# A change to a kernel

A Trainium2 kernel in raw Bass. Each change is traced through the code before it is run; then its result is given, and at the end why.

## The inputs

From the reference program:

~~~python
kernel_name = 'mk_perceiver_d1_seqx_r4_887c45'
~~~

The reference program's inputs, by name, type and shape:

~~~text
x: float32 [16, 64, 1024]
ctx_1024: float32 [16, 1601, 256]
mask_SxS2_ff0: float32 [64, 1601]
L0_attn_w_gate: float32 [2752, 1024]
L0_attn_w_up: float32 [2752, 1024]
L0_attn_w_down: float32 [1024, 2752]
L0_ffn_router_w: float32 [8, 1024]
L0_ffn_router_b: float32 [8]
L0_ffn_A: float32 [8, 16, 1024]
L0_ffn_Bm: float32 [8, 1024, 16]
~~~

## The kernel

This version passes the check below. Parts that the changes do not touch are left out, as marked.

~~~python
from contextlib import ExitStack
import numpy as np
import concourse.bass as bass
import concourse.mybir as mybir
F32 = mybir.dt.float32
F32R = mybir.dt.float32r
BF16 = mybir.dt.bfloat16
I32 = mybir.dt.int32
ALU = mybir.AluOpType
ACT = mybir.ActivationFunctionType
AX = mybir.AxisListType
B, S, D = 16, 64, 1024
T, HD = 1601, 32
NH, NG = 32, 8
I = 2752
# ... lines 16 to 18 left out
P = 128
TILES = TOK // P
DK = D // P
EPS = 1e-5
# ... lines 23 to 26 left out
TC = (T + P - 1) // P
TLAST = T - (TC - 1) * P
HALF_G = NG // 2
# ... lines 30 to 46 left out
    def sb(name, shape, dt):
        return ctx.enter_context(nc.sbuf_tensor(f"{phase}_{name}", shape, dt))
    def ps(name, shape):
        return ctx.enter_context(nc.psum_tensor(f"{phase}_{name}", shape, F32))
    def sem(name):
        sems.append(nc.alloc_semaphore(f"{phase}_{name}"))
        return sems[-1]
    return sb, ps, sem
class LayerNorm:
    def __init__(self, nc, ctx, name):
        sem = places(nc, ctx, name)[2]
        self.stats = ctx.enter_context(nc.sbuf_tensor(name + "_stats", [P, 2, 6], F32))
        self.mv = ctx.enter_context(nc.sbuf_tensor(name + "_mv", [P, 2], F32))
        self.sd = ctx.enter_context(nc.sbuf_tensor(name + "_sd", [P, 1], F32))
        self.rs = ctx.enter_context(nc.sbuf_tensor(name + "_rs", [P, 1], F32))
        self.steps_done = sem("steps_done")
        self.var_ready = sem("var_ready")
        self.sd_ready = sem("sd_ready")
    STEPS = 4
    def vector(self, dve, x, out, n, gain, out_ready, halves=None):
        for h in range(2):
            last = dve.bn_stats(self.stats[:, h, :], x[:, h * 512:(h + 1) * 512])
        last.then_inc(self.steps_done, 1)
        dve.wait_ge(self.steps_done, n * self.STEPS + 1)
        dve.bn_aggr(self.mv[:, :], self.stats[:, :, :]).then_inc(self.steps_done, 1)
        dve.wait_ge(self.steps_done, n * self.STEPS + 2)
        dve.tensor_scalar(self.mv[:, 1:2], self.mv[:, 1:2], EPS, None, ALU.add).then_inc(self.var_ready, 1)
        dve.wait_ge(self.sd_ready, n + 1)
        dve.reciprocal(self.rs[:, :], self.sd[:, :]).then_inc(self.steps_done, 1)
        dve.wait_ge(self.steps_done, n * self.STEPS + 3)
        dve.tensor_scalar(self.rs[:, :], self.rs[:, :], gain, None, ALU.mult).then_inc(self.steps_done, 1)
        dve.wait_ge(self.steps_done, n * self.STEPS + 4)
        for to, of in halves or [(out, x)]:
            last = dve.tensor_scalar(to, of, self.mv[:, 0:1], self.rs[:, 0:1], ALU.subtract, ALU.mult)
        last.then_inc(out_ready, 1)
    def scalar(self, act, n):
        act.wait_ge(self.var_ready, n + 1)
        act.activation(self.sd[:, :], self.mv[:, 1:2], ACT.Sqrt).then_inc(self.sd_ready, 1)
def query_stacks(nc, x, qstack):
    with ExitStack() as ctx:
        sb, ps, sem = places(nc, ctx, "queries")
# ... lines 88 to 91 left out
        eye = sb("eye", [P, P], F32)
# ... lines 93 to 96 left out
        x_full = [sem(f"x_full{j}") for j in range(2)]
        q_ready = sem("q_ready")
        q3_ready = sem("q3_ready")
        turned = sem("turned")
# ... lines 101 to 105 left out
        def _(sp):
            def load_queries(t):
                sp.dma_start(xt[:, t % 2, :], x[t * P:(t + 1) * P, :]).then_inc(x_full[t % 2], 16)
            load_queries(0)
            load_queries(1)
            for t in range(TILES):
                if t + 2 < TILES:
                    sp.wait_ge(q_ready, t + 1)
# ... lines 114 to 125 left out
        def _(dve):
            def queries(t):
                j = t % 2
                dve.wait_ge(x_full[j], (t // 2 + 1) * 16)
                ln.vector(dve, xt[:, j, :], q[:, j, :], t, HD ** -0.5, q_ready)
                dve.wait_ge(q_ready, t + 1)
                if t >= 2:
                    dve.wait_ge(turned, (t - 1) * BLK)
                for r in range(3):
                    last = dve.tensor_copy(q3[:, j, :, r, :], q[:, j, :].rearrange("p (h d) -> p h d", d=HD))
                last.then_inc(q3_ready, 1)
# ... lines 137 to 148 left out
        def _(act):
            ln.scalar(act, 0)
            for t in range(TILES):
# ... lines 152 to 156 left out
                for n in range(BLK):
                    act.wait_ge(turned, t * BLK + n + 1)
# ... lines 159 to 163 left out
        def _(pe):
            pe.wait_ge(eye_ready, 2)
            for t in range(TILES):
                pe.wait_ge(q3_ready, t + 1)
                for n in range(BLK):
# ... lines 169 to 173 left out
                    last.then_inc(turned, 1)
def attention(nc, x, ctx_nat, ctx_t, mask, qstack, shifts, x1):
    with ExitStack() as ctx:
        sb, ps, sem = places(nc, ctx, "attn")
# ... lines 178 to 199 left out
        eye = sb("eye", [P, P], F32)
        ones = sb("ones", [P, T], F32)
        row_scores = ps("row_scores", [P, 2048])
        scores = ps("scores", [P, 2, 512])
        o_acc = ps("o_acc", [P, 512])
# ... lines 205 to 208 left out
        mask_full = sem("mask_full")
# ... lines 210 to 245 left out
        def load_vraw(sp, b, u):
            v = ctx_nat[bass.ds(b, 1), :, u * P:(u + 1) * P]
            sp.dma_start(vraw[:, u, 0:TC - 1, :],
                         v[:, 0:(TC - 1) * P].rearrange("o (c p) d -> p (o c) d", p=P)).then_inc(vraw_full[u], 16)
            sp.dma_start(vraw[0:TLAST, u, TC - 1, :],
                         v[:, (TC - 1) * P:T].rearrange("o p d -> (o p) d")).then_inc(vraw_full[u], 16)
# ... lines 252 to 267 left out
        def _(sp):
            for s in start_at_one:
                sp.sem_inc(s)
            for r in range(2):
                sp.dma_start(mask2[r * S:(r + 1) * S, :], mask).then_inc(mask_full, 16)
# ... lines 273 to 281 left out
            def unit(b, u, last):
# ... lines 283 to 288 left out
                if u == 0:
                    sp.wait_ge(x_added, b + 1)
                    sp.dma_start(xr[:, :], x[bass.ds(b * S, S), :]).then_inc(xr_full, 16)
                if not last:
                    sp.wait_ge(khi_done, n + 3)
                    sp.wait_ge(klo_done, n + 3)
                    sp.wait_ge(pv_done, n * STEPS + TC + 1)
# ... lines 296 to 301 left out
                if u == 1:
                    sp.wait_ge(x_added, b + 2)
                    sp.dma_start(x1[bass.ds(b * S, S), :], xo[:, :]).then_inc(x1_stored, 16)
# ... lines 305 to 311 left out
        def _(pool):
# ... lines 313 to 318 left out
            for r in range(2):
                pool.affine_select(out=v, in_=v, compare_op=ALU.not_equal, fill=1.0, base=-r * S,
                                   pattern=[[0, 512 // S], [-1, S]], channel_multiplier=1).then_inc(const_ready, 1)
                pool.wait_ge(const_ready, 4 + r)
            def split_low(n, u):
                pool.wait_ge(khi_done, n + 1)
                pool.tensor_tensor(klo[:, :], kraw[:, u, :], khi[:, :].bitcast(F32),
                                   ALU.subtract).then_inc(klo_done, 1)
            def augment(n, b, u):
# ... lines 328 to 332 left out
                pool.tensor_copy(vaug[0:TLAST, u, TC - 1, :, 0:HD], vr[0:TLAST, TC - 1]).then_inc(vaug_done, 1)
# ... lines 334 to 354 left out
        def _(dve):
            dve.memset(maxima[:, :], 0.0).then_inc(mask_hi, 1)
            dve.wait_ge(mask_full, 32)
            dve.tensor_copy(mask_split[:, :], mask2[:, :]).then_inc(mask_hi, 1)
            dve.wait_ge(const_ready, 5)
            for u in range(2):
                for g in range(HALF_G):
                    dve.tensor_copy(kstack[SPLIT:ROWS, u, g, 0:T], ones[SPLIT:ROWS, :]).then_inc(mask_hi, 1)
                dve.tensor_copy(kstack[:, u, :, T:TE], ones[0:ROWS, 0:HALF_G * (TE - T)].unsqueeze(2)).then_inc(mask_hi, 1)
            dve.tensor_copy(pick[:, :], pickf[:, :]).then_inc(mask_hi, 1)
            dve.wait_ge(mask_hi, 2)
            dve.tensor_tensor(mask_split[S:P, :], mask2[S:P, :], mask_split[S:P, :].bitcast(F32),
                              ALU.subtract).then_inc(mask_ready, 1)
# ... lines 368 to 370 left out
            def row_max(n, m):
# ... lines 372 to 375 left out
                dve.tensor_tensor_reduce(junk[:, :], row_scores[:, 0:T], mask2[:, :], 1.0, -FMAX,
                                         ALU.add, ALU.max, maxima[:, m:m + 1]).then_inc(max_done, 1)
            def negate(n, b, u):
# ... lines 379 to 382 left out
                dve.scalar_tensor_tensor(neg[:, 1, :], maxT[0:8, :], -1.0, neg[:, 0, :].bitcast(F32),
                                         ALU.mult, ALU.subtract).then_inc(neg_ready, 1)
            def normalise(n, b, u, p):
# ... lines 386 to 390 left out
                dve.reciprocal(rden[:, :], o[:, :, HD]).then_inc(rden_ready, 1)
# ... lines 392 to 399 left out
                if u == 1 and p == 1:
                    dve.wait_ge(o_normed, m + 2)
                    dve.wait_ge(xr_full, (b + 1) * 16)
                    dve.tensor_tensor(xo[:, :], xo[:, :], xr[:, :], ALU.add).then_inc(x_added, 1)
# ... lines 404 to 454 left out
        def _(pe):
# ... lines 456 to 467 left out
            def turn_maxima(n, outputs_turned):
# ... lines 469 to 472 left out
                pe.transpose(maxT, maxima[:, :], eye[:, :]).then_inc(maxT_ready, 1)
# ... lines 474 to 536 left out
def fast(nc, x, ctx_nat, ctx_t, mask, x1, w_gate, w_up_t, w_down, s, sk, u_t, router_wt, router_b, a_t, b_t, all_bad, out):
    with ExitStack() as ctx:
        sb, ps, sem = places(nc, ctx, "fast")
        BUFS = 2
        SLOTS = 3
        RING = 3
        PAIR_BUFS = 2
        HALF = 2 * 512
        PER = TC
        ASTEPS = B * PER
        UNITS = 2 * B
        LAST = TC // 2
# ... lines 549 to 557 left out
        row_most = sb("row_most", [S, 1], F32)
        row_inside = sb("row_inside", [S, 1], F32)
        rden = sb("rden", [P, TILES, 2, HALF_G, 2, 2], F32)
        den = sb("den", [P, TILES, 2, HALF_G, 2, 2], F32)
        inside = sb("inside", [P, TILES * NH], F32)
        outside = sb("outside", [P, 1], F32)
        ones = sb("ones", [P, HD], F32)
        eye = sb("eye", [P, P], F32)
        psum = ps("psum", [P, 8, 512])
# ... lines 567 to 573 stand in the diff
        AIM = float(KEEP_OUT + WINDOW - 1)
        PAIRS = TILES // 2
        HT = TILES // 2
# ... lines 577 to 604 left out
        KW, VW = 2 * T + 6, TC * NG * HD
        Z_HI, Z_LO = 0, ZW
        KEYS = [Z_LO, Z_LO + KW + VW + TILES * D]
        XRES = Z_LO + KW + VW
        WIDE = Z_LO + ZW
        THIN = WIDE + 5 * I
        MASK = KEYS[1] + KW + VW
        MASKED = MASK + TC * 4 * S
        XO = MASKED + SLOTS * HALF
# ... lines 614 to 630 left out
        xres = at("xres", XRES, [TILES, D])
        mask_t = at("mask_t", MASK, [TC, 4, S])
        masked = at("masked", MASKED, [SLOTS, HALF])
# ... lines 634 to 637 left out
        mask_s = probs[0:S, 0:1, :].rearrange("s r n -> s (r n)")[:, 0:T]
# ... lines 639 to 743 left out
        before = lambda gi: sum(len(g) for g in GROUPS[:gi])
        steps = [0]
        ones_ready = sem("ones_ready")
# ... lines 747 to 756 stand in the diff
        v_full = [sem(f"v_full{j}") for j in range(BUFS)]
        scores_ready = sem("scores_ready")
        mask_added = sem("mask_added")
# ... lines 760 to 771 left out
        def parts(p):
            if p < LAST:
                return [(0, 2 * p), (0, 2 * p + 1)]
# ... lines 775 to 780 stand in the diff
            return b * (PER - 1) + p - (1 if p > LAST else 0)
        block = ctx.enter_context(nc.Block())
        GATE_ABS_AT = {40: 0, 41: 1, 51: 2, 60: 3}
# ... lines 784 to 818 left out
        def load_v(sp, b):
            v = ctx_nat[b:b + 1]
            sp.dma_start(vraw[b % BUFS][:, 0:TC - 1, :],
                         v[:, 0:(TC - 1) * P].rearrange("o (c p) d -> p (o c) d", p=P)).then_inc(v_full[b % BUFS], 16)
            sp.dma_start(vraw[b % BUFS][0:TLAST, TC - 1, :],
                         v[:, (TC - 1) * P:T].rearrange("o p d -> (o p) d")).then_inc(v_full[b % BUFS], 16)
# ... lines 825 to 837 left out
        def _(sp):
# ... lines 839 to 882 left out
            def store_out(t):
                sp.wait_ge(out_added, t + 1)
                sp.dma_start(out[t * P:(t + 1) * P, :], xin[t][:, :]).then_inc(out_stored, 16)
# ... lines 886 to 897 stand in the diff
            for b in range(B):
                if b == 3:
                    load_gate(1)
                if b + BUFS < B:
# ... lines 902 to 904 left out
                    load_v(sp, b + BUFS)
# ... lines 906 to 948 left out
            for n in range(STEPS):
# ... lines 950 to 953 left out
                if n == MIX_W_AT:
                    sp.dma_start(bias[:, :], router_b.broadcast_to([P, E])).then_inc(mix_full, 16)
# ... lines 956 to 962 left out
        def _(pool):
            identity(pool, eye[:, :], eye_ready)
# ... lines 965 to 971 left out
            def scale_output(t):
                pool.wait_ge(rden_ready, t + 1)
                rows_of = xo[:, t % 2, :].rearrange("p (m d) -> p m d", d=HD)
                by = rden[:, t].rearrange("p u g q h -> p (u g q h)").unsqueeze(2).broadcast_to([P, NH, HD])
                pool.tensor_tensor(rows_of, rows_of, by, ALU.mult).then_inc(o_normed, 1)
            def add_residual(t):
                pool.wait_ge(o_normed, t + 1)
                pool.tensor_tensor(xres[:, t, :], xo[:, t % 2, :], xres[:, t, :], ALU.add).then_inc(x_added, 1)
            def add_pair(g):
# ... lines 981 to 987 left out
                pool.tensor_tensor(pair[:, n % PAIR_BUFS], both[:, :, 0, :], both[:, :, 1, :], ALU.add).then_inc(paired, 1)
            def split_first(part):
# ... lines 990 to 993 left out
                ks = slice(0, DK // 2) if part == 1 else slice(DK // 2, DK)
                pool.wait_ge(g_hi_done, 1)
# ... lines 996 to 1001 stand in the diff
                    split_first(g // PER)
                if g >= SCALE_AT and (g - SCALE_AT) % (2 * PER) == 0:
# ... lines 1004 to 1009 left out
            for n in range(1, LOADS):
# ... lines 1011 to 1015 left out
                pool.tensor_tensor(g_lo[j][:, :, :], g_raw[raw(n)][:, :, :], g_hi[j][:, :, :].bitcast(F32),
                                   ALU.subtract).then_inc(g_lo_done, 1)
            for f in range(IC):
# ... lines 1019 to 1024 left out
                pool.tensor_tensor(u_lo[j][:, :, 0:r], u_raw[j][:, :, 0:r], u_hi[j][:, :, 0:r].bitcast(F32),
                                   ALU.subtract).then_inc(u_lo_done, 1)
            for n in range(STEPS):
# ... lines 1028 to 1033 left out
                pool.tensor_copy(d_hi[j][0:r, :], d_raw[j][0:r, :]).then_inc(d_hi_done, 1)
                pool.wait_ge(d_hi_done, n + 1)
                pool.tensor_tensor(d_lo[j][0:r, :], d_raw[j][0:r, :], d_hi[j][0:r, :].bitcast(F32),
# ... lines 1037 to 1072 stand in the diff
                h = 2 * g + hp
                r = key_rows(p)
                dve.wait_ge(scores_ready, h + 1)
                if h >= SLOTS:
                    dve.wait_ge(exp_done, h + 1 - SLOTS)
                c0, c1 = (c for _, c in parts(p))
                if p == LAST:
                    m = mask_t[0:r, c0].rearrange("p k s -> p (k s)").unsqueeze(1).broadcast_to([r, 4, 256])
                    into = masked[0:r, h % SLOTS, :].rearrange("p (n q) -> p n q", n=4)
                    of = scores[0:r, h % SLOTS].rearrange("p h (c q) -> p (h c) q", c=2)
                else:
                    m = mask_t[0:r, c0:c1 + 1].rearrange("p c k s -> p (c k s)").unsqueeze(1).broadcast_to([r, 2, 512])
                    into = masked[0:r, h % SLOTS, :].rearrange("p (h n) -> p h n", h=2)
                    of = scores[0:r, h % SLOTS]
                dve.tensor_tensor(into, of, m, ALU.add).then_inc(mask_added, 1)
            def invert(t):
                dve.wait_ge(o_spread, 4 * t + 4)
                dve.reciprocal(rden[:, t], den[:, t]).then_inc(rden_ready, 1)
# ... lines 1091 to 1098 left out
            def normalise(t):
# ... lines 1100 to 1102 left out
                ln2.vector(dve, xres[:, t, :], zin[t], t, 1.0, z_ready)
            def take_z_low(t, h):
                dve.wait_ge(z_hi_done, 2 * t + h + 1)
                ks, ts = slice(4 * h, 4 * h + 4), slice(t * P, (t + 1) * P)
                dve.tensor_tensor(z_lo[:, ks, ts], bank[4 + h].rearrange("p (k t) -> p k t", t=P),
                                  z_hi[:, ks, ts].bitcast(F32), ALU.subtract).then_inc(z_lo_done, 1)
# ... lines 1109 to 1119 left out
            dve.tensor_scalar(inside[:, :], every, RDEN_LEAST, None, ALU.is_ge).then_inc(checked, 1)
            dve.wait_ge(checked, 1)
            dve.scalar_tensor_tensor(inside[:, :], every, RDEN_MOST, inside[:, :], ALU.is_le, ALU.mult).then_inc(checked, 1)
# ... lines 1123 to 1129 stand in the diff
            dve.wait_ge(checked, 5)
            def guess(p):
                dve.wait_ge(mag_ready, 2 * p + 2)
# ... lines 1133 to 1136 left out
            def search(p, r):
# ... lines 1138 to 1142 left out
                for t in (a,) if r < ROUNDS - 1 else (a, b):
                    done(dve.tensor_scalar(below[0], mag[t % MAGS], cut[:, r, t:t + 1], None, ALU.is_lt, ALU.add,
                                           accum_out=count[:, t:t + 1]))
                    dve.wait_ge(step, steps[0])
                if r == ROUNDS - 1:
                    done(dve.tensor_scalar(off[:, r, both], count[:, both], -AIM, None, ALU.add))
                    dve.wait_ge(step, steps[0])
                    return
                dve.tensor_scalar(off[:, r, a:a + 1], count[:, a:a + 1], -AIM, None, ALU.add)
                dve.wait_ge(summed, p * (ROUNDS - 1) + r + 1)
                done(dve.tensor_scalar(off[:, r, b:b + 1], count[:, b:b + 1], 0.5, I / 2 - AIM, ALU.mult, ALU.add))
# ... lines 1154 to 1157 left out
                else:
                    dve.tensor_tensor(db[:, :], cut[:, r, both], cut[:, r - 1, both], ALU.subtract)
                    done(dve.tensor_tensor(da[:, :], f, off[:, r - 1, both], ALU.subtract))
                    dve.wait_ge(step, steps[0])
                    done(dve.scalar_tensor_tensor(da[:, :], da[:, :], 0.0, da[:, :], ALU.is_equal, ALU.add))
                    dve.wait_ge(step, steps[0])
                    done(dve.reciprocal(da[:, :], da[:, :]))
# ... lines 1165 to 1172 left out
                dve.tensor_tensor(cut[:, r + 1, both], cut[:, r, both], da[:, :],
                                  ALU.subtract).then_inc(cut_ready, 1)
# ... lines 1175 to 1221 left out
            dve.tensor_tensor(bad[:, :], bad[:, :], outside[:, :], ALU.add).then_inc(bad_ready, 1)
# ... lines 1223 to 1232 left out
            def take_low(n):
# ... lines 1234 to 1238 left out
                dve.tensor_tensor(h_lo[n % HS][0:r, 0:w], t_h[n % 2][0:r, 0:w], h_hi[n % HS][0:r, 0:w].bitcast(F32),
                                  ALU.subtract).then_inc(h_lo_done, 1)
            def add_in(gi):
                dve.wait_ge(xin_full, 16 * before(gi + 1))
                dve.wait_ge(d_done, IC * (gi + 1))
                for i, t in enumerate(GROUPS[gi]):
                    for o in range(2):
                        dve.tensor_tensor(xin[t][:, o * 512:(o + 1) * 512], bank[2 * i + o][:, :],
                                          xin[t][:, o * 512:(o + 1) * 512], ALU.add).then_inc(added, 1)
# ... lines 1248 to 1257 left out
            def pick(p, r):
# ... lines 1259 to 1277 left out
                if r == 1:
                    dve.tensor_tensor(diff[:, ts], best2[:, 1, ts], best2[:, 0, ts], ALU.subtract).then_inc(gate_ready, 1)
# ... lines 1280 to 1301 left out
            def add_out(t):
                dve.wait_ge(mixed, t + 1)
                for o, b in enumerate(out_banks(t)):
                    last = dve.tensor_tensor(xin[t][:, o * 512:(o + 1) * 512], bank[b][:, :],
                                             xin[t][:, o * 512:(o + 1) * 512], ALU.add)
# ... lines 1307 to 1347 left out
            dve.wait_ge(bad_summed, 1)
            dve.tensor_copy(all_bad, bank[6][0:HD, 0:1]).then_inc(bad_copied, 1)
            add_out(7)
# ... lines 1351 to 1366 stand in the diff
                r = key_rows(p)
                act.wait_ge(mask_added, h + 1)
                if g >= RING and hp == 0:
                    act.wait_ge(pv_done, g + 1 - RING)
                    act.wait_ge(paired, pairs_before(g + 1 - RING))
                act.activation(probs[0:r, g % RING, hp * HALF:(hp + 1) * HALF], masked[0:r, h % SLOTS, :],
                               ACT.Exp).then_inc(exp_done, 1)
            def copy_output(n):
# ... lines 1375 to 1377 left out
                act.copy(od_sb[:, :], o_acc[:, n % 2, :]).then_inc(o_copied, 1)
            def spread_output(n):
# ... lines 1380 to 1384 left out
                out = xo[b2 * S:(b2 + 1) * S, t % 2, :].rearrange("s (u g q h d) -> s u h q g d", u=2, g=HALF_G, q=2, h=2)
                for h in range(2):
                    turned = o_acc[h * S:(h + 1) * S, u, 0:256].rearrange("p (q g d) -> p q g d", q=2, g=HALF_G)
                    act.copy(out[:, u, h], turned)
                for h in range(2):
# ... lines 1390 to 1396 stand in the diff
                for u, at in ((0, COPY0_AT), (1, COPY1_AT)):
                    if g >= at and (g - at) % PER == 0:
                        copy_output(2 * ((g - at) // PER) + u)
# ... lines 1400 to 1402 left out
            def take_z_high(t, h):
                act.wait_ge(z_turned, 2 * t + h + 1)
                act.copy(z_hi[:, 4 * h:4 * h + 4, t * P:(t + 1) * P],
# ... lines 1406 to 1412 left out
            def take_weights(n):
# ... lines 1414 to 1419 left out
                act.copy(g_hi[n % 2][:, :, :], g_raw[raw(n)][:, :, :]).then_inc(g_hi_done, 1)
# ... lines 1421 to 1474 left out
            for i in range(2 * IC):
# ... lines 1476 to 1479 left out
                act.copy(u_out[i % OUTS][0:rows(f), :], bank[i % 4][0:rows(f), :]).then_inc(u_copied, 1)
# ... lines 1481 to 1489 left out
            def take_high(n):
# ... lines 1491 to 1495 left out
                act.copy(h_hi[n % HS][0:r, 0:w], t_h[n % 2][0:r, 0:w]).then_inc(h_hi_done, 1)
            def take_zt(t):
                for q, b in enumerate(z_banks(t)):
# ... lines 1499 to 1501 left out
                    act.copy(zt[t % 2][:, 4 * q:4 * q + 4, :], bank[b][:, :].rearrange("p (k c) -> p k c", c=P)
# ... lines 1503 to 1507 left out
            def take_hwt(t):
# ... lines 1509 to 1511 left out
                act.copy(hwt[:, t % 2, :], bank[hw_bank(t)][:, 0:P]).then_inc(hwt_ready, 1)
# ... lines 1513 to 1536 left out
            take_hwt(6)
            take_hwt(7)
        @block.tensor
# ... lines 1540 to 1555 stand in the diff
                                        eye[0:S, 0:S])
                last.then_inc(mask_turned, 1)
            turn_queries(0)
            turn_mask()
# ... lines 1560 to 1572 stand in the diff
                            pe.wait_ge(mask_added, 2 * g + hp + 1 - SLOTS)
                        for h in (2 * hp, 2 * hp + 1):
                            q = slice(h * HD, (h + 1) * HD)
                            last = pe.matmul(scores[0:r, (2 * g + hp) % SLOTS, h % 2, i * 256:(i + 1) * 256],
# ... lines 1577 to 1579 left out
            def weigh(g):
# ... lines 1581 to 1585 left out
                for i, (u, c) in enumerate(parts(p)):
# ... lines 1587 to 1590 left out
                    for h in range(4):
                        q = slice(h * HD, (h + 1) * HD)
                        last = pe.matmul(o_acc[q, u, 0:256], vraw[b % BUFS][0:r, c, u * P + h * HD:u * P + (h + 1) * HD],
                                         probs[0:r, g % RING, (2 * h + i) * 256:(2 * h + i + 1) * 256],
                                         start=first, stop=final, skip_group_check=True)
                    if p == LAST:
                        for h in range(4):
                            last = pe.matmul(o_acc[h * HD:(h + 1) * HD, u, 256:512], ones[0:r, :],
# ... lines 1599 to 1601 left out
            def sum_up(g):
# ... lines 1603 to 1609 left out
                for h in range(4):
                    last = pe.matmul(o_acc[h * HD:(h + 1) * HD, u, 256:512], ones[:, :], pair[:, n % PAIR_BUFS, h, :],
# ... lines 1612 to 1731 left out
            def turn_hw(t):
# ... lines 1733 to 1745 left out
                pe.transpose(bank[hw_bank(t)][:, 0:P], hw[:, t % 2, :], eye[:, :]).then_inc(hw_turned, 1)
# ... lines 1747 to 1795 left out
def transposed_split(nc, x1, z_hi, z_lo):
    with ExitStack() as ctx:
        sb, ps, sem = places(nc, ctx, "z")
        xt = sb("xt2", [P, TILES, D], F32)
        z = sb("z", [P, 2, D], F32)
        eye = sb("eye", [P, P], F32)
# ... lines 1802 to 1804 left out
        x_full = [sem(f"x2_full{t}") for t in range(TILES)]
        z_ready = sem("z_ready")
        turned = sem("z_turned")
# ... lines 1808 to 1811 left out
        def _(sp):
            for t in range(TILES):
                sp.dma_start(xt[:, t, :], x1[t * P:(t + 1) * P, :]).then_inc(x_full[t], 16)
# ... lines 1815 to 1818 left out
        def _(dve):
            def normalise(t):
                dve.wait_ge(x_full[t], 16)
                if t >= 2:
                    dve.wait_ge(turned, 2 * (t - 1))
                ln.vector(dve, xt[:, t, :], z[:, t % 2, :], t, 1.0, z_ready)
            normalise(0)
            for t in range(TILES):
                if t + 1 < TILES:
                    normalise(t + 1)
                for h in range(2):
                    dve.wait_ge(hi_done, 2 * t + h + 1)
                    ks, ts = slice(4 * h, 4 * h + 4), slice(t * P, (t + 1) * P)
                    dve.tensor_tensor(z_lo[:, ks, ts], bank[(2 * t + h) % 4][:, :, :], z_hi[:, ks, ts].bitcast(F32),
                                      ALU.subtract).then_inc(lo_done, 1)
        @block.scalar
        def _(act):
            ln.scalar(act, 0)
            for t in range(TILES):
                if t + 1 < TILES:
                    ln.scalar(act, t + 1)
                for h in range(2):
                    act.wait_ge(turned, 2 * t + h + 1)
# ... lines 1842 to 1844 left out
        def _(pe):
            pe.wait_ge(eye_ready, 2)
            for t in range(TILES):
                pe.wait_ge(z_ready, t + 1)
                for h in range(2):
# ... lines 1850 to 1854 left out
                    last.then_inc(turned, 1)
class Search:
# ... lines 1857 to 1859 left out
        sb, _, sem = places(nc, ctx, name)
# ... lines 1861 to 1896 left out
    def vector(self, dve):
        top = float(1 << 30)
        dve.memset(self.bitf[:, :], top).then_inc(self.step_done, 1)
        dve.memset(self.thr, 0).then_inc(self.step_done, 1)
        dve.memset(self.limit[:, 0:self.MINE], KEEP_OUT - 0.5).then_inc(self.step_done, 1)
        dve.memset(self.limit[:, self.MINE:], 2.0 * KEEP_OUT - I - 0.5).then_inc(self.step_done, 1)
        dve.wait_ge(self.step_done, 4)
        dve.tensor_copy(self.cand[:, :], self.bitf[:, :]).then_inc(self.cand_ready, 1)
        dve.wait_ge(self.mag_ready, GROUP)
        with dve.Fori(0, self.ROUNDS) as n:
            base = n * self.STEPS + 4
            dve.wait_ge(self.cand_ready, n + 1)
            for t in range(self.MINE):
                last = dve.tensor_scalar(self.below[:, t, :], self.mag[:, t, :], self.cand[:, t:t + 1].bitcast(F32),
                                         None, ALU.is_lt, ALU.add, accum_out=self.count[:, t:t + 1])
            last.then_inc(self.counted, 1)
            dve.wait_ge(self.counted, n + 1)
            dve.wait_ge(self.summed, n + 1)
            dve.tensor_tensor(self.fewer[:, :], self.count[:, :], self.limit[:, :],
                              ALU.is_lt).then_inc(self.step_done, 1)
            dve.wait_ge(self.step_done, base + 1)
            dve.tensor_tensor(self.taken[:, :], self.fewer[:, :], self.bitf[:, :],
                              ALU.mult).then_inc(self.step_done, 1)
            dve.wait_ge(self.step_done, base + 2)
            dve.tensor_scalar(self.bitf[:, :], self.bitf[:, :], 0.5, None, ALU.mult).then_inc(self.step_done, 1)
            dve.tensor_tensor(self.thr, self.thr, self.taken[:, :], ALU.bitwise_or).then_inc(self.step_done, 1)
            dve.wait_ge(self.step_done, base + 3)
            dve.tensor_copy(self.bit[:, :], self.bitf[:, :]).then_inc(self.step_done, 1)
            dve.wait_ge(self.step_done, base + 5)
            dve.tensor_tensor(self.cand[:, :], self.thr, self.bit[:, :], ALU.bitwise_or).then_inc(self.cand_ready, 1)
            dve.sem_inc(self.step_done, 2)
        self.settle(dve)
    def settle(self, dve):
# ... lines 1930 to 1936 left out
        dve.tensor_scalar(self.need[:, a], self.count[:, a], -1.0, float(KEEP_OUT), ALU.mult,
                          ALU.add).then_inc(self.settled, 1)
        dve.wait_ge(self.settled, 2)
        dve.tensor_scalar(self.short[:, m], self.upto[:, m], KEEP_OUT - 0.5, None, ALU.is_lt).then_inc(self.settled, 1)
        dve.tensor_tensor(self.count[:, m], self.count[:, m], self.upto[:, m], ALU.subtract).then_inc(self.settled, 1)
        dve.wait_ge(self.settled, 4)
        dve.tensor_scalar(self.count[:, m], self.count[:, m], float(I), None, ALU.add).then_inc(self.settled, 1)
        dve.tensor_copy(self.taken[:, m], self.short[:, m]).then_inc(self.settled, 1)
        dve.wait_ge(self.settled, 6)
        dve.tensor_tensor(self.thr[:, m], self.thr[:, m], self.taken[:, m], ALU.add).then_inc(self.settled, 1)
        dve.tensor_tensor(self.upto[:, m], self.upto[:, m], self.count[:, m], ALU.subtract).then_inc(self.settled, 1)
# ... lines 1948 to 1950 left out
        dve.tensor_tensor(self.count[:, m], self.count[:, m], self.upto[:, m], ALU.add).then_inc(self.settled, 1)
        dve.wait_ge(self.settled, 10)
        dve.tensor_scalar(self.need[:, m], self.count[:, m], -1.0, float(KEEP_OUT), ALU.mult,
                          ALU.add).then_inc(self.settled, 1)
def project(nc, name, w, z_hi, z_lo, out, search=None):
    with ExitStack() as ctx:
        sb, ps, sem = places(nc, ctx, name)
# ... lines 1958 to 1994 left out
        def _(pool):
            def split(n, j, first):
# ... lines 1997 to 2002 left out
                pool.tensor_tensor(lo[:, j], raw[:, :, :], hi[:, j].bitcast(F32), ALU.subtract).then_inc(lo_done, 1)
# ... lines 2004 to 2041 left out
def kept_rows(nc, group, s_in, u_in, thr, need, h_hi, h_lo):
    with ExitStack() as ctx:
        sb, ps, sem = places(nc, ctx, f"kept{group}")
# ... lines 2045 to 2049 left out
        eye = sb("eye", [P, P], F32)
# ... lines 2051 to 2060 left out
        turned = sem("turned")
# ... lines 2062 to 2070 left out
        def _(sp):
            for t in range(GROUP):
                r = (group * GROUP + t) * P
                if t >= 2:
                    sp.wait_ge(turned, (t - 1) * QUADS)
# ... lines 2076 to 2086 left out
        def _(dve):
# ... lines 2088 to 2097 left out
            for t in range(GROUP):
# ... lines 2099 to 2110 left out
                dve.scalar_tensor_tensor(equal[:, :], mag[:, t % 2], v, equal[:, :],
                                         ALU.is_gt, ALU.add).then_inc(keep_done, 1)
# ... lines 2113 to 2119 left out
        def _(act):
            for t in range(GROUP + 1):
# ... lines 2122 to 2128 left out
                for c in range(QUADS):
                    n = (t - 1) * QUADS + c
                    act.wait_ge(turned, n + 1)
# ... lines 2132 to 2136 left out
        def _(pe):
            pe.wait_ge(eye_ready, 2)
            for t in range(GROUP):
                pe.wait_ge(h_ready, t + 1)
                for c in range(QUADS):
# ... lines 2142 to 2147 left out
                    last.then_inc(turned, 1)
def down(nc, group, w_down, h_hi, h_lo, x1, x2, search=None):
    with ExitStack() as ctx:
        sb, ps, sem = places(nc, ctx, f"down{group}")
# ... lines 2152 to 2184 left out
        def round_high(copy, eng, k):
# ... lines 2186 to 2188 left out
            copy(hi[0:rows(k), k % 2, :], raw[0:rows(k), k % RAWS, :]).then_inc(hi_done, 1)
        def take_low(eng, k):
            eng.wait_ge(hi_done, k + 1)
            eng.tensor_tensor(lo[0:rows(k), k % 2, :], raw[0:rows(k), k % RAWS, :],
                              hi[0:rows(k), k % 2, :].bitcast(F32), ALU.subtract).then_inc(lo_done, 1)
# ... lines 2194 to 2209 left out
        def _(dve):
# ... lines 2211 to 2217 left out
            for t in range(GROUP):
                dve.tensor_tensor(xin[:, t, :], acc[:, t, :], xin[:, t, :], ALU.add).then_inc(added, 1)
# ... lines 2220 to 2231 left out
def mixture(nc, name, x2, router_wt, router_b, a_t, b_t, out):
    with ExitStack() as ctx:
        sb, ps, sem = places(nc, ctx, name)
# ... lines 2235 to 2241 left out
        eye = sb("eye", [P, P], F32)
# ... lines 2243 to 2264 left out
        x_full = [sem(f"x3_full{t}") for t in range(TILES)]
        z_ready = sem("z3_ready")
        turned = sem("z3_turned")
# ... lines 2268 to 2282 left out
        def _(sp):
            sp.dma_start(bias[:, :], router_b.broadcast_to([P, E])).then_inc(bias_full, 16)
            for t in range(TILES):
                sp.dma_start(xt[:, t, :], x2[t * P:(t + 1) * P, :]).then_inc(x_full[t], 16)
# ... lines 2287 to 2297 left out
        def _(act):
# ... lines 2299 to 2302 left out
            for t in range(TILES):
                if t + 1 < TILES:
                    ln.scalar(act, t + 1)
                for q in range(2):
                    act.wait_ge(turned, 2 * t + q + 1)
                    if q == 0 and t >= 2:
                        act.wait_ge(h_ready, t - 1)
                    act.copy(zt[:, t % 2, 4 * q:4 * q + 4, :], zbank[q][:, :, :]).then_inc(zt_ready, 1)
            act.wait_ge(gate_ready, 1)
            act.activation(gate[:, 1, :], diff[:, :], ACT.Exp).then_inc(exp_ready, 1)
            for t in range(TILES):
# ... lines 2314 to 2316 left out
                act.copy(hwt[:, t % 2, :], tbank[:, (t % 2) * P:(t % 2 + 1) * P]).then_inc(hwt_ready, 1)
        @block.vector
        def _(dve):
            dve.wait_ge(bias_full, 16)
            def normalise(t):
                dve.wait_ge(x_full[t], 16)
# ... lines 2323 to 2445 left out
    x, ctx = np.asarray(x), np.asarray(ctx_1024)
# ... lines 2447 to 2470 left out
~~~

## The check

Each version is built for the chip and then run in the instruction-level simulator with its race detector on. The run must end, and the outputs must be finite and agree with the reference within bounds. A version can fail by a data race, a semaphore race, a deadlock, NaN or inf, wrong values, a read of memory that it has not written, or a refusal by the build. The simulator fills memory that was never written with NaN and refuses most reads of bytes that still belong to an earlier tile. The race detector takes semaphore waits and drains, with what follows from them, as order. Queue order serves between TensorE's matmuls and transposes, except in the row-tile case below; on another engine it does not order a compute instruction's write after an earlier compute instruction's read, whatever the distance. It also counts as data races, when nothing orders them, two engines on one PSUM bank and 32-partition quadrant, reads included; two matmuls from different row tiles of one tiling mode into one bank and quadrant; and two Pool instructions in which different Q7 cores both read or both write the same 16 partitions, the cores being counted from each operand's start partition. A wait on an engine's compute instruction covers its earlier compute instructions. Most reads of SBUF or PSUM bytes last written under another tensor's name are refused, padding included.

## Change 1, to the kernel above

~~~diff
--- before.py
+++ after.py
@@ -567,7 +567,10 @@
         scores = psum[:, 0:6, :].rearrange("p (j h) n -> p j h n", h=2)
         o_acc = psum[:, 6:8, :]
         bank = [psum[:, i, :] for i in range(8)]
-        ln1 = LayerNorm(nc, ctx, "fast_ln1")
+        q_stats = sb("q_stats", [P, TILES, 2, 6], F32)
+        q_mv = sb("q_mv", [P, TILES, 2], F32)
+        q_sd = sb("q_sd", [P, TILES], F32)
+        q_rs = sb("q_rs", [P, TILES], F32)
         ln2 = LayerNorm(nc, ctx, "fast_ln2")
         ROUNDS = 7
         START, SLOPE, WINDOW = 0.755, 5.3e-4, 4
@@ -747,10 +750,16 @@
         eye_ready = sem("eye_ready")
         mask_full = sem("mask_full")
         mask_step = sem("mask_step")
+        mask_centred = sem("mask_centred")
         mask_turned = sem("mask_turned")
         mask_copied = sem("mask_copied")
         x_full = [sem(f"x_full{t}") for t in range(TILES)]
-        q_ready = sem("q_ready")
+        q_step = sem("q_step")
+        q_var_ready = sem("q_var_ready")
+        q_sd_ready = sem("q_sd_ready")
+        q_rs_ready = sem("q_rs_ready")
+        q_by_dve = sem("q_by_dve")
+        q_by_pool = sem("q_by_pool")
         q_turned = sem("q_turned")
         q_copied = sem("q_copied")
         k_full = [sem(f"k_full{j}") for j in range(BUFS)]
@@ -775,6 +784,15 @@
             if p == LAST:
                 return [(0, TC - 1), (1, TC - 1)]
             return [(1, 2 * (p - LAST - 1)), (1, 2 * (p - LAST - 1) + 1)]
+        Q_GROUPS = ((0, 1), (1, 4), (4, 8))
+        Q_DVE = (0, 5, 7)
+        Q_POOL = (1, 2, 3, 4, 6)
+        def turned_into(t):
+            return [o_acc[:, u, :] if t == 6 else scores[:, 2 if t == 7 else t % SLOTS, u, :] for u in range(2)]
+        def query_parts(t):
+            to = masked[:, t % SLOTS, :].rearrange("p (u g k d) -> p u g k d", u=2, g=HALF_G, k=4)
+            of = xres[:, t, :].rearrange("p (u g k d) -> p u g k d", u=2, g=HALF_G, k=4)
+            return [(to[:, u], of[:, u]) for u in range(2)]
         key_rows = lambda p: TLAST if p == LAST else P
         def pairs_before(g):
             b, p = divmod(g, PER)
@@ -886,12 +904,11 @@
             def store_x1(t):
                 sp.wait_ge(x_added, t + 1)
                 sp.dma_start(x1[t * P:(t + 1) * P, :], xres[:, t, :]).then_inc(x1_stored[t], 16)
-            sp.dma_start(mask_s, mask).then_inc(mask_full, 16)
             for t in range(TILES):
                 sp.dma_start(xres[:, t, :], x[t * P:(t + 1) * P, :]).then_inc(x_full[t], 16)
-                if t == 1:
+                if t == 5:
                     load_k(sp, 0)
-                    load_v(sp, 0)
+            load_v(sp, 0)
             load_k(sp, 1)
             load_v(sp, 1)
             load_gate(0)
@@ -996,6 +1013,17 @@
                 last = pool.tensor_tensor(g_lo[0][:, ks, :], g_raw[0][:, ks, :], g_hi[0][:, ks, :].bitcast(F32), ALU.subtract)
                 if part == 2:
                     last.then_inc(g_lo_done, 1)
+            pool.wait_ge(mask_full, 16)
+            pool.wait_ge(mask_step, 1)
+            pool.tensor_scalar(mask_s, mask_s, row_most[:, 0:1], None, ALU.subtract).then_inc(mask_centred, 1)
+            for t in Q_POOL:
+                pool.wait_ge(x_full[t], 16)
+                pool.wait_ge(q_rs_ready, 2 if t < 4 else 3)
+                if t >= SLOTS:
+                    pool.wait_ge(q_turned, 2 * (t + 1 - SLOTS))
+                for to, of in query_parts(t):
+                    last = pool.tensor_scalar(to, of, q_mv[:, t, 0:1], q_rs[:, t:t + 1], ALU.subtract, ALU.mult)
+                last.then_inc(q_by_pool, 1)
             for g in range(ASTEPS):
                 add_pair(g)
                 if g % PER == LAST and g // PER < 3:
@@ -1037,36 +1065,57 @@
                                    ALU.subtract).then_inc(d_lo_done, 1)
         @block.vector
         def _(dve):
-            def prepare_mask():
+            def most_of_mask():
                 dve.wait_ge(mask_full, 16)
                 dve.tensor_reduce(row_most[:, :], mask_s, AX.X, ALU.max).then_inc(mask_step, 1)
+            def check_mask():
                 dve.wait_ge(mask_step, 1)
-                dve.tensor_scalar(mask_s, mask_s, row_most[:, 0:1], None, ALU.subtract).then_inc(mask_step, 1)
                 dve.tensor_scalar(row_inside[:, :], row_most[:, :], MASK_MOST, None, ALU.is_le).then_inc(mask_step, 1)
-                dve.wait_ge(mask_step, 3)
+                dve.wait_ge(mask_step, 2)
                 dve.scalar_tensor_tensor(row_inside[:, :], row_most[:, :], -MASK_MOST, row_inside[:, :], ALU.is_ge,
                                          ALU.mult).then_inc(mask_step, 1)
-            def spread_mask():
-                dve.wait_ge(mask_turned, 1)
-                for c in range(TC):
-                    r = TLAST if c == TC - 1 else P
-                    last = dve.tensor_copy(mask_t[0:r, c], o_acc[0:r, c // 8, c % 8 * S:(c % 8 + 1) * S]
-                                           .unsqueeze(1).broadcast_to([r, 4, S]))
-                last.then_inc(mask_copied, 1)
+            def query_stats(t):
+                dve.wait_ge(x_full[t], 16)
+                for h in range(2):
+                    last = dve.bn_stats(q_stats[:, t, h, :], xres[:, t, h * 512:(h + 1) * 512])
+                last.then_inc(q_step, 1)
+                dve.wait_ge(q_step, 2 * t + 1)
+                dve.bn_aggr(q_mv[:, t, :], q_stats[:, t, :, :]).then_inc(q_step, 1)
+            def query_variance(n):
+                a, b = Q_GROUPS[n]
+                dve.wait_ge(q_step, 2 * b)
+                dve.tensor_scalar(q_mv[:, a:b, 1], q_mv[:, a:b, 1], EPS, None, ALU.add).then_inc(q_var_ready, 1)
+            def query_scale(n):
+                a, b = Q_GROUPS[n]
+                dve.wait_ge(q_sd_ready, n + 1)
+                dve.reciprocal(q_sd[:, a:b], q_sd[:, a:b]).then_inc(q_sd_ready, 1)
+                dve.wait_ge(q_sd_ready, n + 2)
+                dve.tensor_scalar(q_rs[:, a:b], q_sd[:, a:b], HD ** -0.5, None, ALU.mult).then_inc(q_rs_ready, 1)
             def queries(t):
-                dve.wait_ge(x_full[t], 16)
-                if t >= 2:
-                    dve.wait_ge(q_turned, 2 * (t - 1))
-                to = masked[:, t % 2, :].rearrange("p (u k g d) -> p u g k d", u=2, g=HALF_G, k=4)
-                of = xres[:, t, :].rearrange("p (u g k d) -> p u g k d", u=2, g=HALF_G, k=4)
-                ln1.vector(dve, xres[:, t, :], None, t, HD ** -0.5, q_ready, [(to[:, u], of[:, u]) for u in range(2)])
+                dve.wait_ge(q_rs_ready, 1 if t == 0 else 3)
+                if t >= SLOTS:
+                    dve.wait_ge(q_turned, 2 * (t + 1 - SLOTS))
+                for to, of in query_parts(t):
+                    last = dve.tensor_scalar(to, of, q_mv[:, t, 0:1], q_rs[:, t:t + 1], ALU.subtract, ALU.mult)
+                last.then_inc(q_by_dve, 1)
+            query_stats(0)
+            query_variance(0)
+            most_of_mask()
+            query_scale(0)
             queries(0)
-            prepare_mask()
-            queries(1)
-            spread_mask()
-            for t in range(2, TILES):
-                queries(t)
-            dve.wait_ge(mask_copied, 1)
+            for t in range(1, 4):
+                query_stats(t)
+            query_variance(1)
+            query_stats(4)
+            query_scale(1)
+            check_mask()
+            for t in range(5, TILES):
+                query_stats(t)
+            query_variance(2)
+            query_scale(2)
+            queries(5)
+            queries(7)
+            dve.wait_ge(mask_copied, 4)
             dve.wait_ge(q_turned, 2 * TILES)
             def add_mask(g, hp):
                 p = g % PER
@@ -1123,7 +1172,7 @@
             dve.wait_ge(checked, 2)
             dve.tensor_reduce(outside[:, :], inside[:, :], AX.X, ALU.min).then_inc(checked, 1)
             dve.wait_ge(checked, 3)
-            dve.wait_ge(mask_step, 4)
+            dve.wait_ge(mask_step, 3)
             dve.tensor_tensor(outside[0:S, :], outside[0:S, :], row_inside[:, :], ALU.mult).then_inc(checked, 1)
             dve.wait_ge(checked, 4)
             dve.tensor_scalar(outside[:, :], outside[:, :], -1.0, 1.0, ALU.mult, ALU.add).then_inc(checked, 1)
@@ -1351,16 +1400,34 @@
             dve.wait_ge(bad_copied, 1)
         @block.scalar
         def _(act):
-            ln1.scalar(act, 0)
-            ln1.scalar(act, 1)
-            for t in range(TILES):
-                if t + 2 < TILES:
-                    ln1.scalar(act, t + 2)
-                for u in range(2):
+            def query_deviation(n):
+                a, b = Q_GROUPS[n]
+                act.wait_ge(q_var_ready, n + 1)
+                act.activation(q_sd[:, a:b], q_mv[:, a:b, 1], ACT.Sqrt).then_inc(q_sd_ready, 1)
+            def take_queries(t):
+                for u, turned in enumerate(turned_into(t)):
                     act.wait_ge(q_turned, 2 * t + u + 1)
                     act.copy(qT[:, 2 * t:2 * t + 2, u, :].rearrange("p b (k s) -> p k b s", s=S),
-                             scores[:, t % SLOTS, u, :].rearrange("p (k b s) -> p k b s", b=2, s=S)
-                             ).then_inc(q_copied, 1)
+                             turned.rearrange("p (k b s) -> p k b s", b=2, s=S)).then_inc(q_copied, 1)
+            def spread_mask(c0, c1):
+                act.wait_ge(mask_turned, 1)
+                r = TLAST if c0 == TC - 1 else P
+                act.copy(mask_t[0:r, c0:c1], o_acc[0:r, c0 // 8, c0 % 8 * S:(c0 % 8 + c1 - c0) * S]
+                         .rearrange("p (c s) -> p c s", s=S).unsqueeze(2).broadcast_to([r, c1 - c0, 4, S])
+                         ).then_inc(mask_copied, 1)
+            act.dma_start(mask_s, mask).then_inc(mask_full, 16)
+            query_deviation(0)
+            take_queries(0)
+            spread_mask(0, 4)
+            query_deviation(1)
+            spread_mask(4, 8)
+            spread_mask(8, TC - 1)
+            spread_mask(TC - 1, TC)
+            for t in range(1, 4):
+                take_queries(t)
+            query_deviation(2)
+            for t in range(4, TILES):
+                take_queries(t)
             def exponential(g, hp):
                 p = g % PER
                 h = 2 * g + hp
@@ -1390,7 +1457,6 @@
                     sums = o_acc[h * S:(h + 1) * S, u, 256:512].rearrange("p (q g d) -> p q g d", q=2, g=HALF_G)
                     last = act.copy(den[b2 * S:(b2 + 1) * S, t].rearrange("s u g q h -> s u h q g")[:, u, h], sums[:, :, :, 0])
                 last.then_inc(o_spread, 1)
-            act.wait_ge(mask_turned, 1)
             for g in range(ASTEPS):
                 exponential(g, 0)
                 exponential(g, 1)
@@ -1540,16 +1606,21 @@
         def _(pe):
             pe.wait_ge(eye_ready, 2)
             def turn_queries(t):
-                pe.wait_ge(q_ready, t + 1)
-                if t >= SLOTS:
-                    pe.wait_ge(q_copied, 2 * (t + 1 - SLOTS))
-                heads = masked[:, t % 2, :].rearrange("p (u k m) -> p u k m", u=2, k=4)
-                for u in range(2):
+                if t in Q_DVE:
+                    pe.wait_ge(q_by_dve, Q_DVE.index(t) + 1)
+                else:
+                    pe.wait_ge(q_by_pool, Q_POOL.index(t) + 1)
+                if t == 6:
+                    pe.wait_ge(mask_copied, 4)
+                elif t >= SLOTS:
+                    pe.wait_ge(q_copied, 12 if t == 7 else 2 * (t + 1 - SLOTS))
+                heads = masked[:, t % SLOTS, :].rearrange("p (u k m) -> p u k m", u=2, k=4)
+                for u, to in enumerate(turned_into(t)):
                     for k in range(4):
-                        last = pe.transpose(scores[:, t % SLOTS, u, k * P:(k + 1) * P], heads[:, u, k], eye[:, :])
+                        last = pe.transpose(to[:, k * P:(k + 1) * P], heads[:, u, k], eye[:, :])
                     last.then_inc(q_turned, 1)
             def turn_mask():
-                pe.wait_ge(mask_step, 2)
+                pe.wait_ge(mask_centred, 1)
                 for c in range(TC):
                     r = TLAST if c == TC - 1 else P
                     last = pe.transpose(o_acc[0:r, c // 8, c % 8 * S:(c % 8 + 1) * S], mask_s[:, c * P:c * P + r],
@@ -1560,13 +1631,14 @@
             for t in range(1, TILES):
                 turn_queries(t)
             pe.wait_ge(ones_ready, 1)
-            pe.wait_ge(q_copied, 2 * TILES)
-            pe.wait_ge(mask_copied, 1)
+            pe.wait_ge(q_copied, 10)
             def score(g):
                 b, p = divmod(g, PER)
                 r = key_rows(p)
                 if p == 0:
                     pe.wait_ge(k_full[b % BUFS], (b // BUFS + 1) * 32)
+                if g == 1:
+                    pe.wait_ge(q_copied, 2 * TILES)
                 for i, (u, c) in enumerate(parts(p)):
                     for hp in range(2):
                         if i == 0 and 2 * g + hp >= SLOTS:
~~~

### Trace

1. The hunks in order.
 - ln1 is replaced by q_stats, q_mv, q_sd and q_rs (small SBUF tensors).
 - q_ready is replaced by q_step, q_var_ready, q_sd_ready, q_rs_ready, q_by_dve and q_by_pool; mask_centred is added.
 - Q_GROUPS, Q_DVE, Q_POOL, `turned_into` and `query_parts` are new; masked slots become t % 3.
 - SP: the mask load leaves this queue, and load_k(0) and load_v(0) move later.
 - Pool: subtracts row_most from mask_s and normalises tiles 1, 2, 3, 4, 6.
 - DVE: statistics, grouped variance and scale, and tiles 0, 5, 7.
 - The mask_step wait goes from 4 to 3.
 - ACT: mask DMA, grouped Sqrt, query copies and mask spreading; one mask_turned wait goes.
 - PE: turns read slot t % 3, tile 6 goes into banks 6 and 7, tile 7 into scores slot 2; waits of q_copied 10, then 16.

2. Statistics. `query_stats(t)` increments q_step after its second bn_stats and waits 2t + 1, then bn_aggr increments. For t = 0 the values are 1, 2; for t = 3 they are 7, 8; for t = 7 they are 15, 16. `query_variance` waits 2b, which is 2, 8 and 16. DVE alone increments q_step. These counts close.

3. Mask. ACT issues the DMA of mask_s and it increments mask_full by 16. DVE waits 16, reduces into row_most and raises mask_step to 1. Pool waits for both, subtracts in place from SBUF, and raises mask_centred. PE waits for mask_centred 1. `check_mask` takes mask_step to 2, waits 2, and ends at 3, matching the later wait of 3. The Pool write of mask_s follows the DVE read by semaphore. This closes.

4. Does each Sqrt result reach its reciprocal? ACT has `act.activation(q_sd[:, a:b], q_mv[:, a:b, 1], ACT.Sqrt).then_inc(q_sd_ready, 1)`. DVE has `dve.wait_ge(q_sd_ready, n + 1)`, then `dve.reciprocal(q_sd[:, a:b], q_sd[:, a:b]).then_inc(q_sd_ready, 1)`, then `dve.wait_ge(q_sd_ready, n + 2)`. Both engines raise the same semaphore.
 - n = 0: Sqrt(0) gives 1, wait 1 passes, reciprocal(0) gives 2, wait 2 passes. Sqrt(1) cannot interfere yet, since it needs q_var_ready 2, issued after that wait.
 - n = 1: DVE waits for 2. The value is already 2 from Sqrt(0) and its own reciprocal(0). Nothing from Sqrt(1) is needed.
 - reciprocal(1) then reads and writes q_sd[:, 1:4] in place while ACT's Sqrt(1) writes the same bytes.

5. Could another chain order Sqrt(1) before reciprocal(1)? DVE between query_variance(1) and query_scale(1) runs `query_stats(4)`, which waits for x_full[4] and q_step 9, neither touched by ACT. ACT reaches query_deviation(1) after take_queries(0) and spread_mask(0, 4), which wait for q_turned and mask_turned. DVE waits for neither at that point. No edge runs from Sqrt(1) to reciprocal(1) or back, so the pair is unordered on every schedule. Timing may well place Sqrt(1) first, as DVE has a whole tile of statistics in between, but the detector takes semaphore waits and drains as order, not timing.

6. The following wait of 3 can be met either by Sqrt(1) or by reciprocal(1), so it is also ambiguous. It comes after the overlapping access. For n = 2 the wait is again 3, which reciprocal(1) and Sqrt(1) (in total 4) already exceed, so q_sd[:, 4:8] has the same fault. If the reciprocal ran first it would also read unwritten bytes.

7. Query layout. Previously `to` was viewed as "p (u k g d) -> p u g k d", so in memory each k held a run (g d) of 128. Now it is "p (u g k d) -> p u g k d". PE still takes `rearrange("p (u k m) -> p u k m", u=2, k=4)` and turns heads[:, u, k]. Chunk 1 used to be k = 1 with all four g; it is now g = 1 with all four k. The scores use q = h*HD:(h+1)*HD as the key group, and the output is still unpacked by "(u g q h d)". The printed lines therefore pair query heads with other key groups, giving finite wrong values if the run got so far.

8. Slots and banks. Tiles 3, 4, 5 wait for q_turned 2, 4, 6 before reusing masked slots 0, 1, 2. Tile 6 waits for 8 and tile 7 for 10. Tile 6 is turned into banks 6 and 7 after mask_copied 4, and spread_mask makes exactly four increments. Tile 7 goes to slot 2 after q_copied 12, so tile 5 has been copied out. score(0) uses slots 0 and 1, last held by tiles 3 and 4, and q_copied 10 covers those; g = 1 waits for 16. These close.

9. Pool's operands. Tiles 1 to 3 wait for q_rs_ready 2 and tiles 4 and 6 for 3; DVE alone raises it to 1, 2, 3. All Pool operands are in SBUF. The spread copies on ACT read PSUM and write fp32 SBUF, which the Trainium skill's PSUM page permits. The mask's banks 6 and 7 are read only by ACT after mask_turned.

10. Weighing. The unordered Sqrt(1) and reciprocal(1) on q_sd[:, 1:4] are certain on every schedule and arise early, before the ambiguous wait of 3 and long before any output comparison exposes the head order. The VectorE page of the Trainium skill gives no cross-engine order without a semaphore. The forecast is a data race on q_sd, with a semaphore race on q_sd_ready as the nearest alternative.

Verdict before the run: it fails with a data race (chance of passing: 3 in 100).

### Result

The version failed with a data race.

~~~text
RaceCondition: Single-core race (core 0)
READ(fast_q_sd) without proper synchronization with prior op WRITE(fast_q_sd) which is Activation instruction #6, but this READ is only synchronized with Activation instructions through #2.
Prior Instruction I-4885 : ACT Activation wait:S[fast_q_var_ready]>=2 out=[dt.float32@fast_q_sd_set+1:[[8, 128], [1, 3]]] in=[dt.float32@fast_q_mv_set+3:[[16, 128], [2, 3]], 0, 1, 0] func=ActivationFunctionType.Sqrt  update:S[fast_q_sd_ready]++1
Current Instruction I-1834 : DVE Reciprocal wait:S[fast_q_sd_ready]>=2 out=[dt.float32@fast_q_sd_set+1:[[8, 128], [1, 3]]] in=[dt.float32@fast_q_sd_set+1:[[8, 128], [1, 3]]]  update:S[fast_q_sd_ready]++1
~~~

## Trying a fix

Steps 4 to 6 found it: Reciprocal's own wait S[fast_q_sd_ready]>=2 covers Activation only through #2, not Sqrt #6. Both engines count, so group n needs 2n + 1, then 2n + 2. Step 7's head order needs its separate repair in `query_parts`, restoring `(u k g d)`.

~~~diff
--- before.py
+++ after.py
@@ -791,5 +791,5 @@
             return [o_acc[:, u, :] if t == 6 else scores[:, 2 if t == 7 else t % SLOTS, u, :] for u in range(2)]
         def query_parts(t):
-            to = masked[:, t % SLOTS, :].rearrange("p (u g k d) -> p u g k d", u=2, g=HALF_G, k=4)
+            to = masked[:, t % SLOTS, :].rearrange("p (u k g d) -> p u g k d", u=2, g=HALF_G, k=4)
             of = xres[:, t, :].rearrange("p (u g k d) -> p u g k d", u=2, g=HALF_G, k=4)
             return [(to[:, u], of[:, u]) for u in range(2)]
@@ -1088,7 +1088,7 @@
             def query_scale(n):
                 a, b = Q_GROUPS[n]
-                dve.wait_ge(q_sd_ready, n + 1)
+                dve.wait_ge(q_sd_ready, 2 * n + 1)
                 dve.reciprocal(q_sd[:, a:b], q_sd[:, a:b]).then_inc(q_sd_ready, 1)
-                dve.wait_ge(q_sd_ready, n + 2)
+                dve.wait_ge(q_sd_ready, 2 * n + 2)
                 dve.tensor_scalar(q_rs[:, a:b], q_sd[:, a:b], HD ** -0.5, None, ALU.mult).then_inc(q_rs_ready, 1)
             def queries(t):
~~~

The waits become 1, 2, 3, 4, 5 and 6. The next Sqrt needs a variance that DVE issues after the previous reciprocal's wait, so the shared count has one order and cannot deadlock. The view keeps its shape and puts the four key groups in each turned chunk. Bank and slot counts recount cleanly; the remaining risk is an ordering or memory fault in left-out lines, such as the first weighing into banks 6 and 7. Chance of passing: 86 in 100.

The patched version passed the check.

The pass confirms that waits of 1 to 6 order each Sqrt, its reciprocal and the scaling, and that outputs agree once the view is `(u k g d)` again. It cures the fault by adding only the order that each reciprocal needs after its own Sqrt, and each scaling after its reciprocal, and gives up nothing of the change; the patched version was not run on a chip. No run tested either hunk alone, so the need for the view's repair rests on reading. No further place in the printed lines of the change shows the slip.

## Why change 1 failed

The rule comes from the message and the check: a wait orders only the increments that it needs. In the old kernel `LayerNorm` raised `sd_ready` from ACT alone, and its reciprocal raised `steps_done`.

For the head order the rule is that writer and reader of a buffer must split it alike: `heads[:, u, k]` needs one k over all four g.

A chip would be exposed too. The architecture page of the Trainium skill calls unsynchronised access by parallel engines a real hazard. A late Sqrt(1) would let the reciprocal take unwritten bytes. Whether timing would hide this is not run.

The trace in hindsight. The forecast of the trace was right. Steps 4 and 5 decided it, and the message confirms the pair and the range, since its offset 1 and count 3 are `q_sd[:, 1:4]`.

The weaker waits of step 6 follow from the same shared semaphore and are gone in the patched version. The head order of step 7 is a second fault by the code, and the patched version writes "p (u k g d) -> p u g k d" again. Step 8 did not trace the first `weigh` into banks 6 and 7 after tile 6; the lines that order it are left out, and the passing run reports no race there.

To carry over. Where two engines raise one semaphore, add up every increment that can come before each wait, and check that the wait's value cannot be reached without the increment of the producer whose data is read next. Regrouping a per-item step calls for this count again.
